# A change to a kernel

A Trainium2 kernel in Tile for eight cores. Each change is traced through the code before it is run; then its result is given, and at the end why.

## The reference

~~~python
import numpy as np
import jax
import jax.numpy as jnp
def _softmax(x, axis=-1):
    return jax.nn.softmax(x, axis=axis)
def _gelu(x):
    return jax.nn.gelu(x, approximate=True)
def _silu(x):
    return jax.nn.silu(x)
def _sigmoid(x):
    return jax.nn.sigmoid(x)
def _layernorm(x, axis=-1, eps=1e-05):
    m = jnp.mean(x, axis=axis, keepdims=True)
    v = jnp.var(x, axis=axis, keepdims=True)
    return (x - m) / jnp.sqrt(v + eps)
def _scatter_add(tgt, idx, src, axis=0):
    return tgt.at[idx].add(src)
def _segment_sum(src, seg, n):
    return jax.ops.segment_sum(src, seg, n)
kernel_name = 'mk_xattn_ffn_d1_seqx_r8_9f8753'
def setup_float32(seed: int=0):
    np.random.seed(seed)
    _w = jnp.asarray
    def _rec_inputs():
        import jax
        import jax.numpy as jnp
        _rk = jax.random.key(0)
        x = -0.0003929 + 0.9999 * jax.random.normal(jax.random.fold_in(_rk, 1), (8, 256, 128), jnp.float32)
        _lenS = 256 - jax.random.randint(jax.random.fold_in(_rk, 7), (8,), 0, max(1, 256 // 4) + 1, jnp.int32)
        _lenS2 = 1601 - jax.random.randint(jax.random.fold_in(_rk, 8), (8,), 0, max(1, 1601 // 4) + 1, jnp.int32)
        _ctx_512P = jax.random.normal(jax.random.fold_in(_rk, 11), (8, 16, 64), jnp.float32)
        _ctx_512c = jax.random.dirichlet(jax.random.fold_in(_rk, 511), 0.3 * jnp.ones((16,), jnp.float32), (8, 1601))
        _ctx_512t = jnp.einsum('bsk,bkd->bsd', _ctx_512c, _ctx_512P)
        _ctx_512t = _ctx_512t * jax.lax.rsqrt(jnp.mean(jnp.square(_ctx_512t)) + 1e-12) * 0.953939
        ctx_512 = 4.13588e-05 + 0.999923 * (_ctx_512t + 0.3 * jax.random.normal(jax.random.fold_in(_rk, 611), (8, 1601, 64), jnp.float32))
        return (x, ctx_512)
    x, ctx_512 = _rec_inputs()
    def _L0_xattn_setup():
        import jax, jax.numpy as jnp
        import numpy as np
        B, LQ, LK = (8, 256, 256)
        QD, KD, VD = (128, 64, 64)
        key = jax.random.key(0)
        ks = jax.random.split(key, 9)
        s = 0.02
        return {'query': jax.random.normal(ks[0], (B, LQ, QD), jnp.float32), 'key': jax.random.normal(ks[1], (B, LK, KD), jnp.float32), 'value': jax.random.normal(ks[2], (B, LK, VD), jnp.float32), 'Wq': jax.random.normal(ks[3], (QD, QD), jnp.float32) * s, 'bq': jnp.zeros((QD,), jnp.float32), 'Wk': jax.random.normal(ks[4], (KD, QD), jnp.float32) * s, 'bk': jnp.zeros((QD,), jnp.float32), 'Wv': jax.random.normal(ks[5], (VD, QD), jnp.float32) * s, 'bv': jnp.zeros((QD,), jnp.float32)}
    _L0_xattn_all = _L0_xattn_setup()
    _L0_xattn_in = {k: v for k, v in _L0_xattn_all.items() if k in ('Wq', 'bq', 'Wk', 'bk', 'Wv', 'bv')}
    del _L0_xattn_all
    def _L0_ffn_setup():
        import jax, jax.numpy as jnp
        import numpy as np
        D, H, O, E, TOPK = (128, 512, 128, 8, 2)
        B, S = (4, 128)
        key = jax.random.key(0)
        ks = jax.random.split(key, 12)
        std = 0.02
        return {'hidden_states': jax.random.normal(ks[0], (B, S, D), dtype=jnp.float32), 'norm_weight': jnp.ones((D,), dtype=jnp.float32), 'router_w': jax.random.normal(ks[1], (E, D), dtype=jnp.float32) * std, 'sw1': jax.random.normal(ks[2], (D, H), dtype=jnp.float32) * (1.0 / np.sqrt(D)), 'sb1': jnp.zeros((H,), dtype=jnp.float32), 'sw2': jax.random.normal(ks[3], (H, O), dtype=jnp.float32) * (1.0 / np.sqrt(H)), 'sb2': jnp.zeros((O,), dtype=jnp.float32), 'ew1': jax.random.normal(ks[4], (E, D, H), dtype=jnp.float32) * (1.0 / np.sqrt(D)), 'eb1': jnp.zeros((E, H), dtype=jnp.float32), 'ew2': jax.random.normal(ks[5], (E, H, O), dtype=jnp.float32) * (1.0 / np.sqrt(H)), 'eb2': jnp.zeros((E, O), dtype=jnp.float32)}
    _L0_ffn_all = _L0_ffn_setup()
    _L0_ffn_in = {k: v for k, v in _L0_ffn_all.items() if k in ('norm_weight', 'router_w', 'sw1', 'sb1', 'sw2', 'sb2', 'ew1', 'eb1', 'ew2', 'eb2')}
    del _L0_ffn_all
    return {'x': x, 'ctx_512': ctx_512, 'L0_xattn_Wq': _L0_xattn_in['Wq'], 'L0_xattn_bq': _L0_xattn_in['bq'], 'L0_xattn_Wk': _L0_xattn_in['Wk'], 'L0_xattn_bk': _L0_xattn_in['bk'], 'L0_xattn_Wv': _L0_xattn_in['Wv'], 'L0_xattn_bv': _L0_xattn_in['bv'], 'L0_ffn_norm_weight': _L0_ffn_in['norm_weight'], 'L0_ffn_router_w': _L0_ffn_in['router_w'], 'L0_ffn_sw1': _L0_ffn_in['sw1'], 'L0_ffn_sb1': _L0_ffn_in['sb1'], 'L0_ffn_sw2': _L0_ffn_in['sw2'], 'L0_ffn_sb2': _L0_ffn_in['sb2'], 'L0_ffn_ew1': _L0_ffn_in['ew1'], 'L0_ffn_eb1': _L0_ffn_in['eb1'], 'L0_ffn_ew2': _L0_ffn_in['ew2'], 'L0_ffn_eb2': _L0_ffn_in['eb2']}
def reference_float32(x, ctx_512, L0_xattn_Wq, L0_xattn_bq, L0_xattn_Wk, L0_xattn_bk, L0_xattn_Wv, L0_xattn_bv, L0_ffn_norm_weight, L0_ffn_router_w, L0_ffn_sw1, L0_ffn_sb1, L0_ffn_sw2, L0_ffn_sb2, L0_ffn_ew1, L0_ffn_eb1, L0_ffn_ew2, L0_ffn_eb2):
    import jax
    import jax.numpy as jnp
    def _L0_xattn_ref(query, key, value, Wq, bq, Wk, bk, Wv, bv):
        import jax, jax.numpy as jnp
        import numpy as np
        B, LQ, LK = (8, 256, 256)
        QD, KD, VD = (128, 64, 64)
        q = jnp.einsum('bld,de->ble', query, Wq) + bq
        k = jnp.einsum('bld,de->ble', key, Wk) + bk
        v = jnp.einsum('bld,de->ble', value, Wv) + bv
        scores = jnp.einsum('bqe,bke->bqk', q, k)
        attn = jax.nn.softmax(scores, axis=-1)
        out = jnp.einsum('bqk,bke->bqe', attn, v)
        return out
    def _L0_ffn_ref(hidden_states, norm_weight, router_w, sw1, sb1, sw2, sb2, ew1, eb1, ew2, eb2):
        import jax, jax.numpy as jnp
        import numpy as np
        D, H, O, E, TOPK = (128, 512, 128, 8, 2)
        B, S = (4, 128)
        b, s, d = hidden_states.shape
        var = jnp.mean(jnp.square(hidden_states), axis=-1, keepdims=True)
        normed = hidden_states * jax.lax.rsqrt(var + 1e-08) * norm_weight
        shared = jnp.maximum(normed @ sw1 + sb1, 0.0) @ sw2 + sb2
        flat = normed.reshape(-1, d)
        T = flat.shape[0]
        probs = jax.nn.sigmoid(flat @ router_w.T)
        scores, idx = jax.lax.top_k(probs, TOPK)
        w = scores / (jnp.sum(scores, axis=-1, keepdims=True) + 1e-06)
        comb = jnp.zeros((T, E), dtype=flat.dtype)
        comb = comb.at[jnp.arange(T)[:, None], idx].add(w)
        h = jnp.maximum(jnp.einsum('td,edh->teh', flat, ew1) + eb1[None, :, :], 0.0)
        eo = jnp.einsum('teh,eho->teo', h, ew2) + eb2[None, :, :]
        routed = jnp.einsum('teo,te->to', eo, comb)
        return shared + routed.reshape(b, s, -1)
    x = x + _L0_xattn_ref(_layernorm(x, axis=-1), ctx_512, ctx_512, L0_xattn_Wq, L0_xattn_bq, L0_xattn_Wk, L0_xattn_bk, L0_xattn_Wv, L0_xattn_bv)
    x = x + _L0_ffn_ref(_layernorm(x, axis=-1), L0_ffn_norm_weight, L0_ffn_router_w, L0_ffn_sw1, L0_ffn_sb1, L0_ffn_sw2, L0_ffn_sb2, L0_ffn_ew1, L0_ffn_eb1, L0_ffn_ew2, L0_ffn_eb2)
    return x
_drawn_inputs = setup_float32
def setup_float32(seed=0):
    import zlib
    import numpy as np
    out = dict(_drawn_inputs(seed))
    spreads = {'L0_xattn_bq': (0.0, 0.278),
     'L0_xattn_bk': (0.0, 0.8),
     'L0_xattn_bv': (0.0, 0.1),
     'L0_ffn_norm_weight': (1.0, 0.2),
     'L0_ffn_sb1': (0.0, 0.1),
     'L0_ffn_sb2': (0.0, 0.1),
     'L0_ffn_eb1': (0.0, 0.1),
     'L0_ffn_eb2': (0.0, 0.1)}
    factors = {}
    for name, (base, spread) in spreads.items():
        noise = np.random.default_rng([zlib.crc32(name.encode()), seed]).standard_normal(out[name].shape)
        drawn = base * np.exp(spread * noise) if base else spread * noise
        out[name] = jnp.asarray(drawn.astype(out[name].dtype))
    for name, factor in factors.items():
        out[name] = (out[name] * factor).astype(out[name].dtype)
    return out
def setup_inputs():
    return {k: jnp.asarray(v).astype(jnp.bfloat16) for k, v in setup_float32(0).items()}
def reference(**inputs):
    out = reference_float32(**{k: v.astype(jnp.float32) for k, v in inputs.items()})
    return jax.tree.map(lambda v: v.astype(jnp.bfloat16), out)
~~~

## The kernel

This version passes the check below.

~~~python
import concourse.bass as bass
from concourse import mybir
from concourse.libnrt import (
    PhysicalAddress,
    get_dma_mask_from_physical,
    logical_to_physical_core_id,
)
BF = mybir.dt.bfloat16
F32 = mybir.dt.float32
ALU = mybir.AluOpType
ACT = mybir.ActivationFunctionType
X = mybir.AxisListType.X
LK = 1601
NT = 13
LAST = LK - 12 * 128
def input_shard_spec():
    ax = ("core_a", "core_b", "hbm")
    return {"x": (ax, None, None), "ctx_512": (ax, None, None)}
def kernel(tc, ins, outs):
    nc = tc.nc
    pe, act, dve, pool_e, sp = nc.tensor, nc.scalar, nc.vector, nc.gpsimd, nc.sync
    ins = {k: v[tuple(slice(None) for _ in v.shape)] for k, v in ins.items()}
    out = outs[0][:, :, :]
    x, ctx = ins["x"], ins["ctx_512"]
    ET = mybir.EngineType
    def row(name):
        return ins[name].rearrange("(o f) -> o f", o=1)
    with (
        nc.allow_non_contiguous_dma(reason="small vectors"),
        tc.sbuf_pool(name="sb", bufs=1) as sb,
        tc.sbuf_pool(name="rot", bufs=4) as rot,
        tc.psum_pool(name="psA", bufs=4) as psA,
        tc.psum_pool(name="psB", bufs=3) as psB,
        tc.psum_pool(name="psC", bufs=1) as psC,
        tc.manual_schedule(engines={ET.PE, ET.Activation, ET.DVE, ET.Pool}),
    ):
        x_sb = sb.tile([128, 2, 128], BF, name="x_sb")
        ctx_sb = sb.tile([128, NT, 64], BF, name="ctx_sb")
        wq = sb.tile([128, 128], BF, name="wq")
        wk = sb.tile([64, 128], BF, name="wk")
        bq = sb.tile([128, 1], BF, name="bq")
        wvb = sb.tile([65, 128], BF, name="wvb")
        vec = sb.tile([9, 128], BF, name="vec")
        cb2 = sb.tile([9, 128], BF, name="cb2")
        b1r = sb.tile([9, 512], BF, name="b1r")
        w1s = [sb.tile([128, n, 512], BF, name=f"w1_{k}") for k, n in enumerate((1, 2, 2, 2, 2))]
        w2s = [sb.tile([128, n, 4, 128], BF, name=f"w2_{k}") for k, n in enumerate((1, 2, 2, 2, 2))]
        def load_experts(g):
            if g == 0:
                sp.dma_start(out=w1s[0][:, 0, :], in_=ins["L0_ffn_sw1"])
                sp.dma_start(
                    out=w2s[0][:, 0, :, :], in_=ins["L0_ffn_sw2"].rearrange("(p b) o -> p b o", b=4)
                )
            else:
                es = slice(2 * g - 2, 2 * g)
                sp.dma_start(out=w1s[g][:], in_=ins["L0_ffn_ew1"][es].rearrange("e d h -> d e h"))
                sp.dma_start(
                    out=w2s[g][:], in_=ins["L0_ffn_ew2"][es].rearrange("e (p b) o -> p e b o", b=4)
                )
        act.dma_start(out=wq[:], in_=ins["L0_xattn_Wq"])
        act.preload_act_table_set("natural_log_exp_and_others")
        sp.dma_start(out=x_sb[:], in_=x[0].rearrange("(p i) d -> p i d", i=2))
        sp.dma_start(out=wk[:], in_=ins["L0_xattn_Wk"])
        pool_e.dma_start(
            out=ctx_sb[:, 0:12, :], in_=ctx[0, 0:1536, :].rearrange("(p j) d -> p j d", j=12)
        )
        sp.dma_start(out=bq[:], in_=ins["L0_xattn_bq"].rearrange("(p f) -> p f", f=1))
        sp.dma_start(out=ctx_sb[0:LAST, 12, :], in_=ctx[0, 1536:LK, :])
        sp.dma_start(out=wvb[0:64, :], in_=ins["L0_xattn_Wv"])
        sp.dma_start(out=wvb[64:65, :], in_=row("L0_xattn_bv"))
        sp.dma_start(out=vec[0:8, :], in_=ins["L0_ffn_router_w"])
        sp.dma_start(out=vec[8:9, :], in_=row("L0_ffn_norm_weight"))
        load_experts(1)
        sp.dma_start(out=b1r[0:8, :], in_=ins["L0_ffn_eb1"])
        sp.dma_start(out=b1r[8:9, :], in_=row("L0_ffn_sb1"))
        load_experts(2)
        sp.dma_start(out=cb2[0:8, :], in_=ins["L0_ffn_eb2"])
        sp.dma_start(out=cb2[8:9, :], in_=row("L0_ffn_sb2"))
        load_experts(3)
        load_experts(4)
        load_experts(0)
        ident = sb.tile([128, 128], BF, name="ident")
        identf = sb.tile([128, 128], F32, name="identf")
        ctxT = sb.tile([65, NT * 128], BF, name="ctxT")
        va = sb.tile([128, NT, 129], BF, name="va")
        warm = sb.tile([128, 512], BF, name="warm")
        eps = sb.tile([128, 1], F32, name="eps")
        eps2 = sb.tile([128, 1], F32, name="eps2")
        every = sb.tile([128, 8, 256], BF, name="every")
        comb = sb.tile([128, 2, 9], F32, name="comb")
        r8 = sb.tile([128, 2, 8], F32, name="r8")
        dve.memset(warm[:], 0.0)
        pool_e.memset(ident[:], 0.0)
        pool_e.affine_select(
            out=ident[:], in_=ident[:], compare_op=ALU.not_equal, fill=1.0, base=0,
            pattern=[[-1, 128]], channel_multiplier=1,
        )
        pool_e.memset(ctxT[64:65, :], 1.0)
        dve.memset(eps[:], 1e-5)
        dve.memset(eps2[:], 1e-13)
        dve.memset(va[:, :, 128:129], 1.0)
        pool_e.tensor_copy(identf[:], ident[:])
        pool_e.memset(comb[:, :, 8:9], 1.0)
        pool_e.memset(r8[:], -1.0)
        pool_e.memset(every[:], 0.0)
        wp = psC.tile([128, 512], F32, name="wp", tag="c")
        def warm_up(n, w=512):
            for _ in range(n):
                pe.matmul(wp[:, 0:w], lhsT=warm[:, 0:128], rhs=warm[:, 0:w], start=True, stop=True)
        warm_up(6)
        st = sb.tile([128, 2, 6], F32, name="st")
        mv = sb.tile([128, 2, 2], F32, name="mv")
        rstd = sb.tile([128, 2], F32, name="rstd")
        xn = sb.tile([128, 2, 128], BF, name="xn")
        xnT = sb.tile([128, 256], BF, name="xnT")
        qs = sb.tile([65, 256], BF, name="qs")
        m_sb = sb.tile([128, 65], BF, name="m_sb")
        bqk = sb.tile([65, 1], F32, name="bqk")
        wqkT = sb.tile([128, 192], BF, name="wqkT")
        dve.memset(m_sb[:, 64:65], 0.0)
        dve.memset(bqk[64:65, :], 0.0)
        def qproj(i):
            sl = slice(i * 128, (i + 1) * 128)
            qp = psB.tile([65, 128], F32, name="qp", tag="b")
            pe.matmul(qp[:], lhsT=m_sb[:], rhs=xnT[:, sl], start=True, stop=True)
            if i == 0:
                act.activation(qs[:, sl], qp[:], ACT.Identity, bias=bqk[:])
            else:
                dve.tensor_scalar(qs[:, sl], qp[:], bqk[:], None, op0=ALU.add)
        def ctx_t(a, b, copy):
            tp = psA.tile([64, 1024], BF, name="tp", tag="a")
            for j in range(a, b):
                n = LAST if j == 12 else 128
                pe.transpose(
                    tp[:, (j - a) * 128 : (j - a) * 128 + n], ctx_sb[0:n, j, :], ident[0:n, 0:n]
                )
            w = min(LK, b * 128) - a * 128
            copy(ctxT[0:64, a * 128 : a * 128 + w], tp[:, 0:w])
        for i in range(2):
            dve.bn_stats(out=st[:, i, :], in_=x_sb[:, i, :])
        for i in range(2):
            dve.bn_aggr(out=mv[:, i, :], in_=st[:, i, :])
        act.activation(rstd[:], mv[:, :, 1], ACT.Ln, bias=eps[:])
        act.activation(rstd[:], rstd[:], ACT.Exp, scale=-0.5)
        wp1 = psB.tile([128, 192], BF, name="wp1", tag="b")
        pe.transpose(wp1[:, 0:128], wq[:], ident[:])
        pe.transpose(wp1[:, 128:192], wk[:], ident[0:64, 0:64])
        warm_up(1)
        act.copy(wqkT[:], wp1[:])
        xp = psB.tile([128, 256], BF, name="xp", tag="b")
        for i in range(2):
            dve.tensor_scalar(
                xn[:, i, :], x_sb[:, i, :], mv[:, i, 0:1], rstd[:, i : i + 1],
                op0=ALU.subtract, op1=ALU.mult,
            )
            pe.transpose(xp[:, i * 128 : (i + 1) * 128], xn[:, i, :], ident[:])
        dve.tensor_copy(xnT[:], xp[:])
        mp = psB.tile([128, 65], F32, name="mp", tag="b")
        pe.matmul(mp[:, 0:64], lhsT=wqkT[:, 0:128], rhs=wqkT[:, 128:192], start=True, stop=True)
        pe.matmul(mp[0:64, 64:65], lhsT=wqkT[:, 128:192], rhs=bq[:], start=True, stop=True)
        act.copy(m_sb[:, 0:64], mp[:, 0:64])
        dve.tensor_copy(bqk[0:64, :], mp[0:64, 64:65])
        ctx_t(0, 4, dve.tensor_copy)
        qproj(0)
        ctx_t(4, 8, act.copy)
        qproj(1)
        pT = sb.tile([128, 2, NT, 128], BF, name="pT")
        groups = ((0, 4), (4, 8), (8, 12), (12, 13))
        def exps(i, g):
            a, b = groups[g]
            n0 = LAST if a == 12 else 128
            sp_ = psB.tile([128, 512], F32, name="sp_", tag="b")
            for j in range(a, b):
                n = LAST if j == 12 else 128
                pe.matmul(
                    sp_[0:n, (j - a) * 128 : (j - a + 1) * 128],
                    lhsT=ctxT[:, j * 128 : j * 128 + n], rhs=qs[:, i * 128 : (i + 1) * 128],
                    start=True, stop=True,
                )
            act.activation(
                pT[0:n0, i, a:b, :],
                sp_[0:n0, 0 : 128 * (b - a)].rearrange("p (j q) -> p j q", q=128), ACT.Exp,
            )
        def values(g):
            a, b = groups[g]
            n0 = LAST if a == 12 else 128
            vv = psA.tile([128, 512], F32, name="vv", tag="a")
            for j in range(a, b):
                n = LAST if j == 12 else 128
                pe.matmul(
                    vv[0:n, (j - a) * 128 : (j - a + 1) * 128],
                    lhsT=ctxT[:, j * 128 : j * 128 + n], rhs=wvb[:], start=True, stop=True,
                )
            dve.tensor_copy(
                va[0:n0, a:b, 0:128],
                vv[0:n0, 0 : 128 * (b - a)].rearrange("p (j o) -> p j o", o=128),
            )
        ovs = {}
        def pv(i, g):
            a, b = groups[g]
            if g == 0:
                ovs[i] = psA.tile([128, 129], F32, name="ov", tag="a")
            for j in range(a, b):
                n = LAST if j == 12 else 128
                pe.matmul(
                    ovs[i][:], lhsT=pT[0:n, i, j, :], rhs=va[0:n, j, :],
                    start=(j == 0), stop=(j == 12),
                )
        x2 = sb.tile([128, 2, 128], F32, name="x2")
        rs = sb.tile([128, 2], F32, name="rs")
        xn2 = sb.tile([128, 2, 128], F32, name="xn2")
        st2 = sb.tile([128, 2, 6], F32, name="st2")
        mv2 = sb.tile([128, 2, 2], F32, name="mv2")
        rstd2 = sb.tile([128, 2], F32, name="rstd2")
        vT = sb.tile([128, 9], F32, name="vT")
        hT = sb.tile([128, 256], BF, name="hT")
        hTf = sb.tile([128, 256], F32, name="hTf")
        def residual(i):
            dve.reciprocal(rs[:, i : i + 1], ovs[i][:, 128:129])
            dve.scalar_tensor_tensor(
                x2[:, i, :], ovs[i][:, 0:128], rs[:, i : i + 1], x_sb[:, i, :],
                op0=ALU.mult, op1=ALU.add,
            )
            dve.bn_stats(out=st2[:, i, :], in_=x2[:, i, :])
            dve.bn_aggr(out=mv2[:, i, :], in_=st2[:, i, :])
        def norm(i):
            act.activation(
                rstd2[:, i : i + 1], mv2[:, i, 1:2], ACT.Ln, bias=eps2[:], scale=1.0 + 1e-8
            )
            act.activation(rstd2[:, i : i + 1], rstd2[:, i : i + 1], ACT.Exp, scale=-0.5)
            dve.tensor_scalar(
                xn2[:, i, :], x2[:, i, :], mv2[:, i, 0:1], rstd2[:, i : i + 1],
                op0=ALU.subtract, op1=ALU.mult,
            )
        def normed(i):
            qsl = slice(i * 128, (i + 1) * 128)
            hp = psB.tile([128, 128], F32, name="hp", tag="b")
            pe.transpose(hp[:], xn2[:, i, :], identf[:])
            act.activation(hT[:, qsl], hp[:], ACT.Copy, scale=vT[:, 8:9])
            dve.tensor_scalar(hTf[:, qsl], hp[:], vT[:, 8:9], None, op0=ALU.mult)
        pr = sb.tile([128, 2, 8], F32, name="pr")
        t8 = sb.tile([128, 2, 8], F32, name="t8")
        pm = sb.tile([128, 2, 8], F32, name="pm")
        den = sb.tile([128, 2], F32, name="den")
        cT = sb.tile([9, 256], BF, name="cT")
        def router(i):
            lg = psB.tile([128, 8], F32, name="lg", tag="b")
            pe.matmul(
                lg[:], lhsT=hTf[:, i * 128 : (i + 1) * 128], rhs=vT[:, 0:8], start=True, stop=True
            )
            act.activation(pr[:, i, :], lg[:], ACT.Exp, scale=-1.0)
            yield
            dve.tensor_scalar(pr[:, i, :], pr[:, i, :], 1.0, None, op0=ALU.add)
            yield
            dve.reciprocal(pr[:, i, :], pr[:, i, :])
            yield
            dve.max(out=t8[:, i, :], in_=pr[:, i, :])
            yield
            dve.tensor_copy(r8[:, i, 0:2], t8[:, i, 0:2])
            dve.scalar_tensor_tensor(
                den[:, i : i + 1], t8[:, i, 0:1], 1e-6, t8[:, i, 1:2], op0=ALU.add, op1=ALU.add
            )
            yield
            dve.match_replace(
                out=pm[:, i, :], in_to_replace=r8[:, i, :], in_values=pr[:, i, :], imm_value=-2.0
            )
            dve.reciprocal(den[:, i : i + 1], den[:, i : i + 1])
            yield
            dve.scalar_tensor_tensor(
                comb[:, i, 0:8], pm[:, i, :], 0.0, pr[:, i, :], op0=ALU.is_lt, op1=ALU.mult
            )
            yield
            dve.tensor_scalar(
                comb[:, i, 0:8], comb[:, i, 0:8], den[:, i : i + 1], None, op0=ALU.mult
            )
            yield
        def comb_t(i):
            cp = psB.tile([9, 128], F32, name="cp", tag="b")
            pe.transpose(cp[:], comb[:, i, :], identf[:])
            act.copy(cT[:, i * 128 : (i + 1) * 128], cp[:])
        b1f = sb.tile([128, 4, 9], F32, name="b1f")
        b1h = sb.tile([128, 4, 9], BF, name="b1h")
        nb1 = sb.tile([128, 4, 9], F32, name="nb1")
        acc = sb.tile([128, 2, 128], F32, name="acc")
        mine = sb.tile([128, 2, 128], BF, name="mine")
        owed = [9, 9]
        def weights(e):
            k, s = (0, 0) if e == 8 else (e // 2 + 1, e % 2)
            return w1s[k][:, s, :].rearrange("d (p b) -> d b p", b=4), w2s[k][:, s, :, :]
        def act_blocks(e):
            return 3 if e in (3, 5, 7) else 2
        class Job:
            def __init__(self, e, tiles):
                self.e, self.tiles = e, tiles
                self.na = act_blocks(e)
                self.n = 128 * len(tiles)
                self.per = 512 // self.n
            def up(self):
                w1e, _ = weights(self.e)
                c0 = self.tiles[0] * 128
                self.hs = rot.tile([128, 4, self.n], BF, name="hs", tag=f"hs{self.n}")
                self.hps = []
                for b in range(4):
                    if b % self.per == 0:
                        self.hps.append(psA.tile([128, self.per, self.n], F32, name="hps", tag="a"))
                    pe.matmul(
                        self.hps[-1][:, b % self.per, :], lhsT=w1e[:, b, :],
                        rhs=hT[:, c0 : c0 + self.n], start=True, stop=True,
                    )
            def relu(self):
                for b in range(4):
                    if b < self.na:
                        act.activation(
                            self.hs[:, b, :], self.hps[b // self.per][:, b % self.per, :],
                            ACT.Relu, bias=b1f[:, b, self.e : self.e + 1],
                        )
                m = 4 - self.na
                dve.tensor_tensor(
                    self.hs[:, self.na :, :], self.hps[-1][:, self.per - m : self.per, :],
                    nb1[:, self.na :, self.e : self.e + 1].to_broadcast([128, m, self.n]),
                    op=ALU.max,
                )
            def down(self):
                _, w2e = weights(self.e)
                self.eo = psB.tile([128, len(self.tiles), 128], F32, name="eo", tag="b")
                for s, i in enumerate(self.tiles):
                    for b in range(4):
                        pe.matmul(
                            self.eo[:, s, :], lhsT=self.hs[:, b, s * 128 : (s + 1) * 128],
                            rhs=w2e[:, b, :], start=(b == 0), stop=(b == 3 and self.e != 8),
                        )
                    if self.e == 8:
                        pe.matmul(
                            self.eo[:, s, :], lhsT=cT[:, i * 128 : (i + 1) * 128], rhs=cb2c[:],
                            start=False, stop=True,
                        )
            def combine(self):
                tl = slice(self.tiles[0], self.tiles[-1] + 1)
                m = len(self.tiles)
                if self.e == 8:
                    dve.tensor_tensor(mine[:], self.eo[:], acc[:], op=ALU.add)
                    return
                part = rot.tile([128, m, 128], F32, name="part", tag=f"part{m}")
                if m == 1:
                    dve.tensor_scalar(
                        part[:, 0, :], self.eo[:, 0, :], comb[:, tl, self.e], None, op0=ALU.mult
                    )
                else:
                    dve.tensor_tensor(
                        part[:], self.eo[:],
                        comb[:, tl, self.e : self.e + 1].to_broadcast([128, m, 128]), op=ALU.mult,
                    )
                first = owed[self.tiles[0]] == 9
                for i in self.tiles:
                    owed[i] -= 1
                pool_e.tensor_tensor(
                    acc[:, tl, :], (x2 if first else acc)[:, tl, :], part[:], op=ALU.add
                )
        cb2c = sb.tile([9, 128], BF, name="cb2c")
        corr = sb.tile([128, 9], F32, name="corr")
        def fix_biases():
            cp = psB.tile([128, 9], F32, name="cp", tag="b")
            for e in range(9):
                _, w2e = weights(e)
                for b in range(act_blocks(e), 4):
                    pe.matmul(
                        cp[:, e : e + 1], lhsT=w2e[:, b, :], rhs=b1h[:, b, e : e + 1],
                        start=(b == act_blocks(e)), stop=(b == 3),
                    )
            act.copy(corr[:], cp[:])
            cq = psB.tile([9, 128], F32, name="cq", tag="b")
            pe.transpose(cq[:], corr[:], identf[:])
            dve.tensor_tensor(cb2c[:], cq[:], cb2[:], op=ALU.add)
        def load_vectors():
            vtp = psB.tile([128, 9], BF, name="vtp", tag="b")
            pe.transpose(vtp[:], vec[:], ident[0:9, 0:9])
            dve.tensor_copy(vT[:], vtp[:])
        def load_biases():
            btp = psB.tile([128, 4, 10], BF, name="btp", tag="b")
            b1v = b1r[:].rearrange("e (p b) -> e b p", b=4)
            for b in range(4):
                pe.transpose(btp[:, b, 0:9], b1v[:, b, :], ident[0:9, 0:9])
            dve.tensor_copy(b1f[:], btp[:, :, 0:9])
            pool_e.tensor_copy(b1h[:], b1f[:])
            pool_e.tensor_scalar(nb1[:], b1f[:], -1.0, None, op0=ALU.mult)
        gate = tc.collective(replica_groups=[list(range(8))], shared_outs=[every[:]], sems=1)
        cc = gate.__enter__()
        def drain(gen, n=99):
            for _ in range(n):
                if next(gen, 0) == 0:
                    return
        exps(0, 0)
        values(0)
        ctx_t(8, 13, dve.tensor_copy)
        exps(0, 1)
        values(1)
        exps(0, 2)
        exps(0, 3)
        values(2)
        exps(1, 0)
        values(3)
        pv(0, 0)
        exps(1, 1)
        pv(0, 1)
        exps(1, 2)
        pv(0, 2)
        pv(0, 3)
        residual(0)
        exps(1, 3)
        load_vectors()
        norm(0)
        load_biases()
        pv(1, 0)
        pv(1, 1)
        pv(1, 2)
        pv(1, 3)
        warm_up(2)
        residual(1)
        normed(0)
        t0 = [Job(e, [0]) for e in (0, 1, 2)]
        t1 = [Job(e, [1]) for e in (0, 1, 2)]
        both = [Job(e, [0, 1]) for e in (3, 4, 5, 6, 7, 8)]
        r0, r1 = router(0), router(1)
        t0[0].up()
        warm_up(1)
        next(r0)
        norm(1)
        t0[0].relu()
        drain(r0, 2)
        t0[1].up()
        normed(1)
        drain(r0, 2)
        t0[1].relu()
        drain(r0, 2)
        t0[2].up()
        t0[0].down()
        warm_up(1)
        drain(r0)
        t0[2].relu()
        t0[0].combine()
        next(r1)
        jobs = t0 + t1 + both
        for k in range(3, len(jobs)):
            jobs[k].up()
            if k == 3:
                jobs[1].down()
            jobs[k - 1].down()
            drain(r1, 2)
            jobs[k].relu()
            drain(r1, 2)
            if k == 3:
                jobs[1].combine()
            jobs[k - 1].combine()
            if k == 4:
                comb_t(0)
            if k == 6:
                comb_t(1)
            if k == 7:
                fix_biases()
        jobs[-1].down()
        jobs[-1].combine()
        ov_out = out.flatten().rearrange("(r p f) -> p r f", r=8, p=128)
        mine_f = mine[:].rearrange("p i f -> p (i f)")
        if True:
            for arm in tc.SwitchCoreId([mybir.EngineType.Pool]):
                rank = arm.logical % 8
                if rank == 0:
                    cc.wait_entry_barrier(synchronizes=[every[:]])
                    inc = 0
                    for r in range(1, 8):
                        src = logical_to_physical_core_id(arm.logical + r, arm.node_id_4)
                        inc += bin(get_dma_mask_from_physical(src, arm.pa.phys)).count("1")
                    cc.wait_inc(cc.sems[0], inc, acquire=[every[:]])
                else:
                    root = logical_to_physical_core_id(arm.logical - rank, arm.node_id_4)
                    pa = PhysicalAddress.from_phys(root, node_id=arm.node_id_4)
                    cc.remote_dma(
                        every[:, rank, :], mine_f, remote_sem=cc.sems[0], pid=pa.pnc,
                        routing_id=pa.rid,
                        dma_engine_mask=get_dma_mask_from_physical(arm.pa.phys, root),
                    )
        gate.__exit__(None, None, None)
        sp.dma_start(out=ov_out[:, 0, :], in_=mine_f)
        sp.dma_start(out=ov_out[:, 1:8, :], in_=every[:, 1:8, :])
~~~

## The check

Each version is built for the chip and then run in the instruction-level simulator with its race detector on. The run must end, and the outputs must be finite and agree with the reference within bounds. A version can fail by a data race, a semaphore race, a deadlock, NaN or inf, wrong values, a read of memory that it has not written, or a refusal by the build. The simulator fills memory that was never written with NaN and refuses most reads of bytes that still belong to an earlier tile. Tile gives a tile its slot at its first write; tiles of one tag take their slots in the order in which the code first writes them, while other ready work may be reordered; a deadlock over slots is found when the kernel is built. The race detector takes semaphore waits and drains, with what follows from them, as order. Queue order serves between TensorE's matmuls and transposes, except in the row-tile case below; on another engine it does not order a compute instruction's write after an earlier compute instruction's read, whatever the distance. It also counts as data races, when nothing orders them, two engines on one PSUM bank and 32-partition quadrant, reads included; two matmuls from different row tiles of one tiling mode into one bank and quadrant; and two Pool instructions in which different Q7 cores both read or both write the same 16 partitions, the cores being counted from each operand's start partition. A wait on an engine's compute instruction covers its earlier compute instructions. Most reads of SBUF or PSUM bytes last written under another tensor's name are refused, padding included.

## Change 1, to the kernel above

~~~diff
--- before.py
+++ after.py
@@ -35,14 +35,14 @@
         tc.manual_schedule(engines={ET.PE, ET.Activation, ET.DVE, ET.Pool}),
     ):
         x_sb = sb.tile([128, 2, 128], BF, name="x_sb")
-        ctx_sb = sb.tile([128, NT, 64], BF, name="ctx_sb")
+        ctx_sb = sb.tile([128, NT + 1, 64], BF, name="ctx_sb")
         wq = sb.tile([128, 128], BF, name="wq")
-        wk = sb.tile([64, 128], BF, name="wk")
+        wk = sb.tile([128, 128], BF, name="wk")
         bq = sb.tile([128, 1], BF, name="bq")
         wvb = sb.tile([65, 128], BF, name="wvb")
-        vec = sb.tile([9, 128], BF, name="vec")
-        cb2 = sb.tile([9, 128], BF, name="cb2")
-        b1r = sb.tile([9, 512], BF, name="b1r")
+        vec = sb.tile([128, 128], BF, name="vec")
+        cb2 = sb.tile([128, 128], BF, name="cb2")
+        b1r = sb.tile([128, 512], BF, name="b1r")
         w1s = [sb.tile([128, n, 512], BF, name=f"w1_{k}") for k, n in enumerate((1, 2, 2, 2, 2))]
         w2s = [sb.tile([128, n, 4, 128], BF, name=f"w2_{k}") for k, n in enumerate((1, 2, 2, 2, 2))]
         def load_experts(g):
@@ -57,10 +57,15 @@
                 sp.dma_start(
                     out=w2s[g][:], in_=ins["L0_ffn_ew2"][es].rearrange("e (p b) o -> p e b o", b=4)
                 )
+        dve.memset(wk[64:128, :], 0.0)
+        dve.memset(vec[:], 0.0)
+        pool_e.memset(b1r[:], 0.0)
+        dve.memset(cb2[:], 0.0)
         act.dma_start(out=wq[:], in_=ins["L0_xattn_Wq"])
         act.preload_act_table_set("natural_log_exp_and_others")
         sp.dma_start(out=x_sb[:], in_=x[0].rearrange("(p i) d -> p i d", i=2))
-        sp.dma_start(out=wk[:], in_=ins["L0_xattn_Wk"])
+        sp.dma_start(out=wk[0:64, :], in_=ins["L0_xattn_Wk"])
+        pool_e.memset(ctx_sb[0:LAST, 13, :], 0.0)
         pool_e.dma_start(
             out=ctx_sb[:, 0:12, :], in_=ctx[0, 0:1536, :].rearrange("(p j) d -> p j d", j=12)
         )
@@ -87,7 +92,8 @@
         eps = sb.tile([128, 1], F32, name="eps")
         eps2 = sb.tile([128, 1], F32, name="eps2")
         every = sb.tile([128, 8, 256], BF, name="every")
-        comb = sb.tile([128, 2, 9], F32, name="comb")
+        comb = sb.tile([128, 2, 128], F32, name="comb")
+        corr = sb.tile([128, 128], F32, name="corr")
         r8 = sb.tile([128, 2, 8], F32, name="r8")
         dve.memset(warm[:], 0.0)
         pool_e.memset(ident[:], 0.0)
@@ -100,9 +106,11 @@
         dve.memset(eps2[:], 1e-13)
         dve.memset(va[:, :, 128:129], 1.0)
         pool_e.tensor_copy(identf[:], ident[:])
+        pool_e.memset(comb[:], 0.0)
         pool_e.memset(comb[:, :, 8:9], 1.0)
+        pool_e.memset(corr[:], 0.0)
+        pool_e.memset(every[:], 0.0)
         pool_e.memset(r8[:], -1.0)
-        pool_e.memset(every[:], 0.0)
         wp = psC.tile([128, 512], F32, name="wp", tag="c")
         def warm_up(n, w=512):
             for _ in range(n):
@@ -113,38 +121,33 @@
         rstd = sb.tile([128, 2], F32, name="rstd")
         xn = sb.tile([128, 2, 128], BF, name="xn")
         xnT = sb.tile([128, 256], BF, name="xnT")
-        qs = sb.tile([65, 256], BF, name="qs")
-        m_sb = sb.tile([128, 65], BF, name="m_sb")
-        bqk = sb.tile([65, 1], F32, name="bqk")
-        wqkT = sb.tile([128, 192], BF, name="wqkT")
-        dve.memset(m_sb[:, 64:65], 0.0)
-        dve.memset(bqk[64:65, :], 0.0)
-        def qproj(i):
-            sl = slice(i * 128, (i + 1) * 128)
-            qp = psB.tile([65, 128], F32, name="qp", tag="b")
-            pe.matmul(qp[:], lhsT=m_sb[:], rhs=xnT[:, sl], start=True, stop=True)
-            if i == 0:
-                act.activation(qs[:, sl], qp[:], ACT.Identity, bias=bqk[:])
-            else:
-                dve.tensor_scalar(qs[:, sl], qp[:], bqk[:], None, op0=ALU.add)
+        qs = sb.tile([128, 256], BF, name="qs")
+        m_sb = sb.tile([128, 128], BF, name="m_sb")
+        bqk = sb.tile([128, 1], F32, name="bqk")
+        wqkT = sb.tile([128, 256], BF, name="wqkT")
+        def qproj():
+            qp = psB.tile([128, 256], F32, name="qp", tag="b")
+            pe.matmul(qp[:], lhsT=m_sb[:], rhs=xnT[:], start=True, stop=True)
+            act.activation(qs[:], qp[:], ACT.Identity, bias=bqk[:])
         def ctx_t(a, b, copy):
-            tp = psA.tile([64, 1024], BF, name="tp", tag="a")
+            tp = psA.tile([128, 1024], BF, name="tp", tag="a")
             for j in range(a, b):
                 n = LAST if j == 12 else 128
                 pe.transpose(
-                    tp[:, (j - a) * 128 : (j - a) * 128 + n], ctx_sb[0:n, j, :], ident[0:n, 0:n]
+                    tp[:, (j - a) * 128 : (j - a) * 128 + n],
+                    ctx_sb[0:n, j : j + 2, :].rearrange("p j d -> p (j d)"), ident[0:n, 0:n],
                 )
             w = min(LK, b * 128) - a * 128
-            copy(ctxT[0:64, a * 128 : a * 128 + w], tp[:, 0:w])
+            copy(ctxT[0:64, a * 128 : a * 128 + w], tp[0:64, 0:w])
         for i in range(2):
             dve.bn_stats(out=st[:, i, :], in_=x_sb[:, i, :])
         for i in range(2):
             dve.bn_aggr(out=mv[:, i, :], in_=st[:, i, :])
         act.activation(rstd[:], mv[:, :, 1], ACT.Ln, bias=eps[:])
         act.activation(rstd[:], rstd[:], ACT.Exp, scale=-0.5)
-        wp1 = psB.tile([128, 192], BF, name="wp1", tag="b")
+        wp1 = psB.tile([128, 256], BF, name="wp1", tag="b")
         pe.transpose(wp1[:, 0:128], wq[:], ident[:])
-        pe.transpose(wp1[:, 128:192], wk[:], ident[0:64, 0:64])
+        pe.transpose(wp1[:, 128:256], wk[:], ident[:])
         warm_up(1)
         act.copy(wqkT[:], wp1[:])
         xp = psB.tile([128, 256], BF, name="xp", tag="b")
@@ -155,15 +158,15 @@
             )
             pe.transpose(xp[:, i * 128 : (i + 1) * 128], xn[:, i, :], ident[:])
         dve.tensor_copy(xnT[:], xp[:])
-        mp = psB.tile([128, 65], F32, name="mp", tag="b")
-        pe.matmul(mp[:, 0:64], lhsT=wqkT[:, 0:128], rhs=wqkT[:, 128:192], start=True, stop=True)
-        pe.matmul(mp[0:64, 64:65], lhsT=wqkT[:, 128:192], rhs=bq[:], start=True, stop=True)
-        act.copy(m_sb[:, 0:64], mp[:, 0:64])
-        dve.tensor_copy(bqk[0:64, :], mp[0:64, 64:65])
+        mp = psB.tile([128, 129], F32, name="mp", tag="b")
+        pe.matmul(mp[:, 0:128], lhsT=wqkT[:, 0:128], rhs=wqkT[:, 128:256], start=True, stop=True)
+        pe.matmul(mp[:, 128:129], lhsT=wqkT[:, 128:256], rhs=bq[:], start=True, stop=True)
+        act.copy(m_sb[:], mp[:, 0:128])
+        dve.tensor_copy(bqk[:], mp[:, 128:129])
         ctx_t(0, 4, dve.tensor_copy)
-        qproj(0)
+        qproj()
         ctx_t(4, 8, act.copy)
-        qproj(1)
+        ctx_t(8, 13, dve.tensor_copy)
         pT = sb.tile([128, 2, NT, 128], BF, name="pT")
         groups = ((0, 4), (4, 8), (8, 12), (12, 13))
         def exps(i, g):
@@ -174,7 +177,7 @@
                 n = LAST if j == 12 else 128
                 pe.matmul(
                     sp_[0:n, (j - a) * 128 : (j - a + 1) * 128],
-                    lhsT=ctxT[:, j * 128 : j * 128 + n], rhs=qs[:, i * 128 : (i + 1) * 128],
+                    lhsT=ctxT[:, j * 128 : j * 128 + n], rhs=qs[0:65, i * 128 : (i + 1) * 128],
                     start=True, stop=True,
                 )
             act.activation(
@@ -237,12 +240,12 @@
             hp = psB.tile([128, 128], F32, name="hp", tag="b")
             pe.transpose(hp[:], xn2[:, i, :], identf[:])
             act.activation(hT[:, qsl], hp[:], ACT.Copy, scale=vT[:, 8:9])
-            dve.tensor_scalar(hTf[:, qsl], hp[:], vT[:, 8:9], None, op0=ALU.mult)
+            act.activation(hTf[:, qsl], hp[:], ACT.Copy, scale=vT[:, 8:9])
         pr = sb.tile([128, 2, 8], F32, name="pr")
         t8 = sb.tile([128, 2, 8], F32, name="t8")
         pm = sb.tile([128, 2, 8], F32, name="pm")
         den = sb.tile([128, 2], F32, name="den")
-        cT = sb.tile([9, 256], BF, name="cT")
+        cT = sb.tile([128, 256], BF, name="cT")
         def router(i):
             lg = psB.tile([128, 8], F32, name="lg", tag="b")
             pe.matmul(
@@ -275,7 +278,7 @@
             )
             yield
         def comb_t(i):
-            cp = psB.tile([9, 128], F32, name="cp", tag="b")
+            cp = psB.tile([128, 128], F32, name="cp", tag="b")
             pe.transpose(cp[:], comb[:, i, :], identf[:])
             act.copy(cT[:, i * 128 : (i + 1) * 128], cp[:])
         b1f = sb.tile([128, 4, 9], F32, name="b1f")
@@ -288,7 +291,7 @@
             k, s = (0, 0) if e == 8 else (e // 2 + 1, e % 2)
             return w1s[k][:, s, :].rearrange("d (p b) -> d b p", b=4), w2s[k][:, s, :, :]
         def act_blocks(e):
-            return 3 if e in (3, 5, 7) else 2
+            return 4 if e == 0 else 3 if e in (3, 5, 7) else 2
         class Job:
             def __init__(self, e, tiles):
                 self.e, self.tiles = e, tiles
@@ -315,6 +318,8 @@
                             ACT.Relu, bias=b1f[:, b, self.e : self.e + 1],
                         )
                 m = 4 - self.na
+                if m == 0:
+                    return
                 dve.tensor_tensor(
                     self.hs[:, self.na :, :], self.hps[-1][:, self.per - m : self.per, :],
                     nb1[:, self.na :, self.e : self.e + 1].to_broadcast([128, m, self.n]),
@@ -334,11 +339,18 @@
                             self.eo[:, s, :], lhsT=cT[:, i * 128 : (i + 1) * 128], rhs=cb2c[:],
                             start=False, stop=True,
                         )
-            def combine(self):
+            def combine(self, direct=False):
                 tl = slice(self.tiles[0], self.tiles[-1] + 1)
                 m = len(self.tiles)
                 if self.e == 8:
                     dve.tensor_tensor(mine[:], self.eo[:], acc[:], op=ALU.add)
+                    return
+                if direct:
+                    for s, i in enumerate(self.tiles):
+                        dve.scalar_tensor_tensor(
+                            acc[:, i, :], self.eo[:, s, :], comb[:, i, self.e : self.e + 1],
+                            acc[:, i, :], op0=ALU.mult, op1=ALU.add,
+                        )
                     return
                 part = rot.tile([128, m, 128], F32, name="part", tag=f"part{m}")
                 if m == 1:
@@ -356,30 +368,29 @@
                 pool_e.tensor_tensor(
                     acc[:, tl, :], (x2 if first else acc)[:, tl, :], part[:], op=ALU.add
                 )
-        cb2c = sb.tile([9, 128], BF, name="cb2c")
-        corr = sb.tile([128, 9], F32, name="corr")
+        cb2c = sb.tile([128, 128], BF, name="cb2c")
         def fix_biases():
             cp = psB.tile([128, 9], F32, name="cp", tag="b")
-            for e in range(9):
+            for e in range(1, 9):
                 _, w2e = weights(e)
                 for b in range(act_blocks(e), 4):
                     pe.matmul(
                         cp[:, e : e + 1], lhsT=w2e[:, b, :], rhs=b1h[:, b, e : e + 1],
                         start=(b == act_blocks(e)), stop=(b == 3),
                     )
-            act.copy(corr[:], cp[:])
-            cq = psB.tile([9, 128], F32, name="cq", tag="b")
+            act.copy(corr[:, 1:9], cp[:, 1:9])
+            cq = psB.tile([128, 128], F32, name="cq", tag="b")
             pe.transpose(cq[:], corr[:], identf[:])
             dve.tensor_tensor(cb2c[:], cq[:], cb2[:], op=ALU.add)
         def load_vectors():
-            vtp = psB.tile([128, 9], BF, name="vtp", tag="b")
-            pe.transpose(vtp[:], vec[:], ident[0:9, 0:9])
-            dve.tensor_copy(vT[:], vtp[:])
+            vtp = psB.tile([128, 128], BF, name="vtp", tag="b")
+            pe.transpose(vtp[:], vec[:], ident[:])
+            dve.tensor_copy(vT[:], vtp[:, 0:9])
         def load_biases():
-            btp = psB.tile([128, 4, 10], BF, name="btp", tag="b")
+            btp = psB.tile([128, 4, 128], BF, name="btp", tag="b")
             b1v = b1r[:].rearrange("e (p b) -> e b p", b=4)
             for b in range(4):
-                pe.transpose(btp[:, b, 0:9], b1v[:, b, :], ident[0:9, 0:9])
+                pe.transpose(btp[:, b, :], b1v[:, b, :], ident[:])
             dve.tensor_copy(b1f[:], btp[:, :, 0:9])
             pool_e.tensor_copy(b1h[:], b1f[:])
             pool_e.tensor_scalar(nb1[:], b1f[:], -1.0, None, op0=ALU.mult)
@@ -391,73 +402,76 @@
                     return
         exps(0, 0)
         values(0)
-        ctx_t(8, 13, dve.tensor_copy)
         exps(0, 1)
         values(1)
         exps(0, 2)
+        values(2)
         exps(0, 3)
-        values(2)
         exps(1, 0)
         values(3)
         pv(0, 0)
+        pv(0, 1)
         exps(1, 1)
-        pv(0, 1)
-        exps(1, 2)
         pv(0, 2)
         pv(0, 3)
         residual(0)
+        exps(1, 2)
+        load_vectors()
+        pv(1, 0)
         exps(1, 3)
-        load_vectors()
+        load_biases()
+        pv(1, 1)
         norm(0)
-        load_biases()
-        pv(1, 0)
-        pv(1, 1)
         pv(1, 2)
         pv(1, 3)
+        residual(1)
         warm_up(2)
-        residual(1)
         normed(0)
-        t0 = [Job(e, [0]) for e in (0, 1, 2)]
-        t1 = [Job(e, [1]) for e in (0, 1, 2)]
-        both = [Job(e, [0, 1]) for e in (3, 4, 5, 6, 7, 8)]
+        t0 = [Job(e, [0]) for e in (0, 1)]
+        t1 = [Job(e, [1]) for e in (0, 1)]
+        both = [Job(e, [0, 1]) for e in (2, 3, 4, 5, 6, 7, 8)]
         r0, r1 = router(0), router(1)
         t0[0].up()
+        norm(1)
         warm_up(1)
         next(r0)
-        norm(1)
         t0[0].relu()
         drain(r0, 2)
         t0[1].up()
+        warm_up(1)
+        drain(r0, 2)
         normed(1)
-        drain(r0, 2)
         t0[1].relu()
-        drain(r0, 2)
-        t0[2].up()
+        drain(r0)
+        t1[0].up()
+        next(r1)
         t0[0].down()
-        warm_up(1)
-        drain(r0)
-        t0[2].relu()
+        t1[0].relu()
+        drain(r1, 2)
         t0[0].combine()
-        next(r1)
+        t1[1].up()
+        t0[1].down()
+        drain(r1, 2)
+        t1[1].relu()
+        drain(r1, 2)
+        t0[1].combine()
         jobs = t0 + t1 + both
-        for k in range(3, len(jobs)):
+        for k in range(4, len(jobs)):
             jobs[k].up()
-            if k == 3:
-                jobs[1].down()
-            jobs[k - 1].down()
-            drain(r1, 2)
+            jobs[k - 2].down()
+            drain(r1, 1)
             jobs[k].relu()
-            drain(r1, 2)
-            if k == 3:
-                jobs[1].combine()
-            jobs[k - 1].combine()
+            drain(r1)
+            jobs[k - 2].combine(direct=k == 10)
             if k == 4:
                 comb_t(0)
             if k == 6:
                 comb_t(1)
             if k == 7:
                 fix_biases()
+        jobs[-2].down()
         jobs[-1].down()
+        jobs[-2].combine(direct=True)
         jobs[-1].combine()
         ov_out = out.flatten().rearrange("(r p f) -> p r f", r=8, p=128)
         mine_f = mine[:].rearrange("p i f -> p (i f)")
~~~

### Trace

1. Hunks in order.
- `ctx_sb` grows to 14 slots of 64 columns. `wk`, `vec`, `cb2` and `b1r` grow to 128 partitions, with memsets before their loads. `wk`'s load is narrowed to `wk[0:64, :]`, and `ctx_sb[0:LAST, 13, :]` is zeroed.
- `comb` and `corr` become 128 columns wide and are zeroed by Pool. The `every` memset moves.
- `qs`, `m_sb`, `bqk` and `wqkT` are padded, and `qproj` becomes one 256-column matmul (tag "b"). `ctx_t` transposes two adjacent slots at once into a 128-partition `tp` (tag "a") and copies `tp[0:64, ...]`.
- `wp1`, `mp`, `cT`, `cp`, `cq`, `vtp`, `btp` and `cb2c` are padded. `hTf` moves to ACT.
- `act_blocks(0)` becomes 4. `combine` gains `direct`. The jobs become 2 + 2 + 7, and the pipeline lags by two.

2. Space. The largest PSUM tiles are `tp` (1024 × 2 B = 2048 B), `qp` (256 × 4 B = 1024 B), `btp` (4 × 128 × 2 B = 1024 B) and `mp` (129 × 4 B = 516 B). Each fits a 2 KiB bank, and the pools hold 4 + 3 + 1 = 8 banks. SBUF growth is a few KiB, small.

3. Padded weights. Is `wk[64:128]` written before its transpose? `dve.memset(wk[64:128, :], 0.0)` does it, and the DMA fills 0:64. So `wp1[:, 128:256]` holds Wk transposed and then 64 zero columns. `m_sb[:, 64:128]` becomes zero, and so does `bqk[64:128]`. Row 64 of `qs` is 0, which the old code made by two memsets. The removed memsets are replaced by computed zeros. Scores take `qs[0:65]` against 65 rows of `ctxT`, so the shapes agree.

4. `vec`, `b1r` and `cb2` are zeroed whole before their DMAs. Tile tracks memset followed by DMA as a write after write and supplies the semaphore. The transposes then read finite data, and only `vtp[:, 0:9]` and `btp[:, :, 0:9]` are used.

5. `ctx_t` by hand. LAST = 1601 − 1536 = 65. The read is `ctx_sb[0:n, j : j + 2, :]`, 128 columns per partition.
- j = 0: n = 128, slots 0 and 1. The Pool DMA writes `ctx_sb[:, 0:12, :]` on all 128 partitions, so every byte is written.
- j = 7: slots 7 and 8, likewise.
- j = 12: n = 65, slots 12 and 13. `ctx_sb[0:LAST, 12, :]` comes from the SP DMA and slot 13 from `pool_e.memset(ctx_sb[0:LAST, 13, :], 0.0)`. Covered.
- j = 11: `n = LAST if j == 12 else 128` gives 128. The read is partitions 0–127 of slots 11 and 12.

6. Who writes slot 12 on partitions 65–127? The bulk load stops at slot 11 (`0:12`). The tail load is `ctx_sb[0:LAST, 12, :]`, partitions 0–64. The new memset touches slot 13 only, and again only partitions 0–64. No other line names `ctx_sb` as an output. So 63 partitions × 64 bf16 columns are never written, and the transpose for j = 11 in `ctx_t(8, 13, dve.tensor_copy)` reads them on every schedule. The earlier version read `ctx_sb[0:n, j, :]`, only slot 11 there, which is why the bytes never mattered.

7. Does the discard in `copy(..., tp[0:64, 0:w])` make this harmless? The unwritten columns become output partitions 64–127 of `tp`. The product is `in.T @ identity`, so NaN in input columns 64–127 stays on those output rows, and rows 0–63 come out right. The values kept would be correct. But the check names a read of memory that the version has not written as a failure in itself, and memory never written holds NaN, so the PE operand is NaN. The discard protects the numbers, not the read.

8. New `hTf` on ACT: `hp` is now read only by ACT, one after the other. Removing the DVE reader leaves no bank pair of reading engines there.

9. Jobs. `jobs` has 11 entries: t0 (e 0, 1), t1 (e 0, 1), both (e 2–8). k runs 4 to 10. k = 4 finishes jobs[2], k = 10 finishes jobs[8] (e 6) with `direct`. Then jobs[9] (e 7) is direct and jobs[10] (e 8) writes `mine`. Each job is combined once. The first combines of tiles 0 and 1 (jobs[0] and jobs[2]) use `x2`, then `acc`. `direct` reads `acc` after Pool's writes; Tile's dependency supplies the wait. Its operands are one PSUM tensor, a pointer scalar and an SBUF tensor, which DVE allows.

10. Slots. `hs128` has 4 first writes over 4 buffers. `hs256` keeps three alive. Each `relu` frees its `hps` before the next `up`, with two banks per pair out of 4. `eo` tiles number at most two at the end, out of 3. No cycle appears.

11. Router and biases. `drain(r0)` precedes `t0[0].combine()`, and `drain(r1)` at k = 4 precedes `jobs[2].combine`. `comb[:, :, 9:128]` is zeroed. With `act_blocks(0) = 4`, `fix_biases` skips e = 0: only `cp[:, 1:9]` is read, and `corr` column 0 stays zero from the memset. `relu` returns at m = 0. `cT` and `cb2c` are written at k = 4, 6 and 7, before the down of e = 8.

12. Forecast. The certain fault is the j = 11 transpose reading slot 12 on partitions 65–127, met before any attention score is computed. It should be reported as a read of memory never written; a report as NaN on the way is the nearest alternative. The only route to a pass is that the stray NaN is ignored because its rows are dropped. The other places close.

Verdict before the run: it reads memory that it has not written, or goes out of bounds (chance of passing: 8 in 100).

### Result

The version passed the check.

## Why change 1 passed

A near version gave wrong values:

~~~text
AssertionError: relative error 6.471448e-02 > 2e-2
assert 0.0647144809162839 < 0.02
~~~

From that version to this one:

~~~diff
--- before.py
+++ after.py
@@ -60,4 +60,5 @@
         dve.memset(wk[64:128, :], 0.0)
         dve.memset(vec[:], 0.0)
+        pool_e.memset(b1r[:], 0.0)
         dve.memset(cb2[:], 0.0)
         act.dma_start(out=wq[:], in_=ins["L0_xattn_Wq"])
@@ -106,5 +107,4 @@
         dve.memset(va[:, :, 128:129], 1.0)
         pool_e.tensor_copy(identf[:], ident[:])
-        pool_e.memset(b1r[:], 0.0)
         pool_e.memset(comb[:], 0.0)
         pool_e.memset(comb[:, :, 8:9], 1.0)
~~~

The place most easily broken is `b1r`. `load_biases` transposes all 128 partitions and uses only `btp[:, :, 0:9]`, so rows 0–8 must keep the biases. `pool_e.memset(b1r[:], 0.0)` stands before both loads, so Tile's write-after-write dependency makes the DMAs land last.

In the near version the same memset is written after `b1r[0:8, :]` and `b1r[8:9, :]` have been loaded. The same dependency then makes the zeros land last: `b1f`, `b1h` and `nb1` lose every first-layer bias. All values stay finite, which fits `relative error 6.471448e-02 > 2e-2`. The two versions differ in nothing else. The deciding rule comes from the language's dependency tracking: overlapping writes to one tile keep their written order.

The j = 11 transpose does read slot 12 on partitions 65–127, which no line writes. Those bytes occupy input columns 64–127, so by `out = in.T @ identity` NaN reaches only `tp` rows 64–127. `copy(ctxT[0:64, ...], tp[0:64, 0:w])` drops them. The pass shows that this read was not refused. The check's wording suggests stricter treatment. A chip run is not run.

The trace in hindsight. Step 7 went wrong. It proved that "rows 0–63 come out right", then took the check's list of failures to mean that the read itself would be refused: "The discard protects the numbers, not the read." The printed text says that never-written memory is filled with NaN, and speaks of refusing a read only for bytes that belong to an earlier tile or were last written under another tensor's name. `ctx_sb` is a single `bufs=1` tile, and nothing after the transpose reads `tp[64:128]`. Tracing the NaN to the last reader would have pointed to a pass, though the check's list of failures left some doubt. Step 12 repeats the error when it calls the j = 11 read "the certain fault"; the route to a pass that it names and sets aside, dropped NaN rows, is the one the run took.

Step 2's list of the largest PSUM tiles is wrong beyond `tp`: `sp_`, `vv`, `wp` and the `hps` tiles are also 2048 B. The conclusion of one bank each stands.

Step 4 was right that the memsets precede the DMAs, and it named the write-after-write order on which the values depend.

To carry over. When a padded tile is zeroed whole and then partly loaded, check that the memset is written before every load. When a widened transpose takes in unwritten columns, follow them to their output rows and check whether any later instruction reads those rows.
